# A change to a kernel

A Trainium2 kernel in raw Bass. Each change is traced through the code before it is run; then its result is given, and at the end why.

## The inputs

From the reference program:

~~~python
kernel_name = 'mk_dlrm_tower_d1_rec_r8_456d15'
~~~

The reference program's inputs, by name, type and shape:

~~~text
dense_ctx: float32 [2048, 16]
ids: int32 [2048, 39]
tbl_0: float32 [1000, 16]
tbl_1: float32 [1000, 16]
tbl_2: float32 [12500, 16]
tbl_3: float32 [1000, 16]
tbl_4: float32 [12500, 16]
tbl_5: float32 [1250, 16]
tbl_6: float32 [1000, 16]
tbl_7: float32 [12500, 16]
tbl_8: float32 [1000, 16]
tbl_9: float32 [125000, 16]
tbl_10: float32 [125000, 16]
tbl_11: float32 [12500, 16]
tbl_12: float32 [12500, 16]
tbl_13: float32 [125000, 16]
tbl_14: float32 [125000, 16]
tbl_15: float32 [125000, 16]
tbl_16: float32 [1250, 16]
tbl_17: float32 [1000, 16]
tbl_18: float32 [12500, 16]
tbl_19: float32 [12500, 16]
tbl_20: float32 [1000, 16]
tbl_21: float32 [1250, 16]
tbl_22: float32 [125000, 16]
tbl_23: float32 [1250, 16]
tbl_24: float32 [1250, 16]
tbl_25: float32 [12500, 16]
tbl_26: float32 [1000, 16]
tbl_27: float32 [125000, 16]
tbl_28: float32 [125000, 16]
tbl_29: float32 [1000, 16]
tbl_30: float32 [125000, 16]
tbl_31: float32 [125000, 16]
tbl_32: float32 [1250, 16]
tbl_33: float32 [1250, 16]
tbl_34: float32 [1000, 16]
tbl_35: float32 [125000, 16]
tbl_36: float32 [1000, 16]
tbl_37: float32 [125000, 16]
tbl_38: float32 [1000, 16]
W_top1: float32 [208, 512]
b_top1: float32 [512]
W_top2: float32 [512, 256]
b_top2: float32 [256]
W_top3: float32 [256, 1]
L0_rec_W0: float32 [128, 1521]
L0_rec_b0: float32 [128]
L0_rec_W1: float32 [128, 2496]
L0_rec_b1: float32 [128]
~~~

## The kernel

This version passes the check below. Parts that the changes do not touch are left out, as marked.

~~~python
from collections import namedtuple
from contextlib import ExitStack
import concourse.bass as bass
import numpy as np
from concourse import mybir
F32 = mybir.dt.float32
F32R = mybir.dt.float32r
I32 = mybir.dt.int32
ALU = mybir.AluOpType
ACT = mybir.ActivationFunctionType
AX_X = mybir.AxisListType.X
P = 128
B, F, D = 2048, 39, 16
H1, OUT = 64, 128
TILES = B // P
HALVES = 2
DH = D // HALVES
COLS = P * DH
BANK = 512
NBANK = COLS // BANK
GROUPS = 3
P0 = GROUPS * F
SHIFT_BASE_STEP = [(0, 1), (3, 1), (6, 1), (0, 0), (17, 0)]
NX = len(SHIFT_BASE_STEP)
X_ORDER = (3, 0, 1, 2, 4)
LEFT = (NX, NX)
LEFT_SHIFTS = (18, 19)
LEFT_ROWS = 32
HALF = P // NBANK
assert LEFT_ROWS * len(LEFT_SHIFTS) == HALF
SPARE = F - LEFT_ROWS
SPARE_FROM = {0: LEFT_ROWS, 3: (LEFT_ROWS + LEFT_SHIFTS[0]) % F, 4: (LEFT_ROWS + LEFT_SHIFTS[1]) % F}
SPARE_PAIRS = ((0, 3), (0, 4))
ROWS0 = P0 + SPARE
LANDED = {j: 16 * (1 + (j in SPARE_FROM)) for j in range(NX)}
LEFT_LANDED = 16 * 2 * NBANK
XROWS = max([b + s * (GROUPS - 1) + F for b, s in SHIFT_BASE_STEP] + [LEFT_ROWS + s for s in LEFT_SHIFTS]
            + [f + SPARE for f in SPARE_FROM.values()])
XD = F * D
PIECES = -(-XD // P)
LAST_PIECE = XD - (PIECES - 1) * P
# ... lines 42 to 68 stand in the diff
UNITS1 = [[(0, j), (1, j), (2, j)] for j in range(RY)] + [[(3, j), (4, j)] for j in range(RY)]
SPLIT_AT0, SPLIT_AT1 = (), (0, 2, 4, 6)
MOST = 3
S_FREE = ((1, 0, 2), NBANK * 4), ((4, 3), NBANK * 8)
# ... lines 73 to 75 left out
STEPS0, STEPS1 = steps_of(UNITS0, SPLIT_AT0), steps_of(UNITS1, SPLIT_AT1)
def parts(unit):
    return (tuple(range(NBANK)),) if len(unit) * NBANK <= MOST else tuple((q,) for q in range(NBANK))
def granules(steps):
# ... lines 80 to 85 stand in the diff
SPLIT_AT = (0, 3, 6, 0, 3, 5, 7, 3)
WT1_USED, FEAT_USED = 4, 1
HID1, HID2 = 512, 256
M1, M2 = HID1 // P, HID2 // P
QB = B // BANK
TILES_PER_Q = TILES // QB
EMBS, IDS = 2, 3
Count = namedtuple("Count", "units plains splits")
def size(steps):
    formed = granules(steps)
# ... lines 96 to 107 left out
C0, C1 = size(STEPS0), size(STEPS1)
PROLOGUE = Count(0, 0, 0)
L0_ODD = C0
L1_EVEN = plus(C0, C0)
L0_EVEN = L1_LAST = plus(C0, C0, C1)
# ... lines 113 to 116 left out
def before(i, turn):
    return Count(*(i * per + at for per, at in zip(PER_TILE, turn)))
def products_of(steps, split):
    return sorted(pair for step in steps for pair in (step[0] if split else step[1]) or ())
PLAIN0 = products_of(STEPS0, False)
PLAIN1, SPLIT1 = products_of(STEPS1, False), products_of(STEPS1, True)
def interaction_kernel(nc, *, dense_t, ids, hot_ids, hot_tables, hot_counts, tables, w0_plain, b0, w1_plain, w1_split, b1,
                       wt1, bt1, wt2, bt2, wt3, ident, out):
    with ExitStack() as ctx:
        def sb(name, shape, dt=F32):
            return ctx.enter_context(nc.sbuf_tensor(name, shape, dt))
        def ps(name, shape):
            return ctx.enter_context(nc.psum_tensor(name, shape, F32))
        def sem(name):
            return ctx.enter_context(nc.semaphore(name))
        x_dram = nc.dram_tensor("x_rows", [TILES, XD + AGAIN * P, P], F32, kind="Internal").ap()
# ... lines 133 to 135 left out
        x_stage = sb("x_stage", [P, PIECES, P])
        head_tiles = sb("x_tiles", [P, NX, COLS])
        x_tiles = head_tiles[0:P0]
        x_rows0 = head_tiles[0:ROWS0]
        left_tiles = sb("left_tiles", [P, 2, BANK])
        s_tiles = sb("s_tiles", [P, RX, COLS])
        t_tiles = sb("t_tiles", [P, HALVES, RY, COLS])
        unit_ring = sb("unit_ring", [P, NUNIT, MOST, BANK])
        high_ring = sb("high_ring", [P, SPLIT_BANKS, BANK], F32R)
        low_ring = sb("low_ring", [P, SPLIT_BANKS, BANK], F32R)
        hidden = sb("hidden", [H1, COLS])
        direct0 = sb("direct0", [P, COLS])
        direct1 = sb("direct1", [P, HALVES, COLS])
        w0_sb = sb("w0_sb", [P, len(PLAIN0), OUT])
        w1_sb = sb("w1_sb", [P, len(PLAIN1), OUT])
        w1_high = sb("w1_high", [P, len(SPLIT1), OUT], F32R)
        w1_low = sb("w1_low", [P, len(SPLIT1), OUT], F32R)
        b0_sb = sb("b0_sb", [P, 1])
# ... lines 154 to 159 stand in the diff
        bt2_sb = sb("bt2_sb", [P, M2])
# ... lines 161 to 175 stand in the diff
        w1_split_in = direct1[:].rearrange("p h c -> p (h c)")[:, 0:len(SPLIT1) * OUT]
        w1_split_in = w1_split_in.rearrange("p (n c) -> p n c", c=OUT)
        wt1_sb = head_tiles[:, 0, :].rearrange("p (a c) -> p a c", c=HID1)
# ... lines 179 to 187 left out
        h1_high, h1_low = (flat[:, H1_AT:FEAT_AT].rearrange("p (m c) -> p m c", c=BANK)
                           for flat in (highs_flat, lows_flat))
        wt2_high, wt2_low = (part[:].rearrange("p n c -> p (n c)")[:, 0:M1 * HID2]
# ... lines 191 to 203 stand in the diff
        gathered = [sem(f"gathered{n}") for n in range(EMBS)]
        gather_begun = sem("gather_begun")
# ... lines 206 to 213 stand in the diff
        hot_written = sem("hot_written")
        transpose_begun = sem("transpose_begun")
        weights_summed = sem("weights_summed")
        weights_high = sem("weights_high")
        weights_split = sem("weights_split")
        feat_zeroed = sem("feat_zeroed")
        dense_in = sem("dense_in")
        x_transposed = sem("x_transposed")
        x_staged = sem("x_staged")
# ... lines 223 to 228 stand in the diff
        highs_formed = sem("highs_formed")
        lows_formed = sem("lows_formed")
        plains_used = sem("plains_used")
        splits_used = sem("splits_used")
        hidden_ready = sem("hidden_ready")
        l0_evacuated = sem("l0_evacuated")
        l1_evacuated = sem("l1_evacuated")
# ... lines 236 to 253 left out
        y_ready = sem("y_ready")
        y_out = sem("y_out")
        consts = ((ident_sb, ident), (w0_plain_in, w0_plain), (b0_sb, b0),
# ... lines 257 to 263 stand in the diff
            rows = x_dram[i]
            return bass.AP(rows.tensor, rows.offset + base * (D * P) + h * COLS,
                           [[D * P, F], [step * D * P, GROUPS], [1, COLS]])
        def spare_view(i, h, j):
            rows = x_dram[i]
            return bass.AP(rows.tensor, rows.offset + SPARE_FROM[j] * (D * P) + h * COLS,
                           [[D * P, SPARE], [1, COLS]])
        def left_view(i, h, side, q):
            rows = x_dram[i]
            shift, apart = ((0, 0), (LEFT_SHIFTS[0], LEFT_SHIFTS[1] - LEFT_SHIFTS[0]))[side]
            return bass.AP(rows.tensor, rows.offset + shift * (D * P) + h * COLS + q * BANK,
                           [[D * P, LEFT_ROWS], [apart * D * P, len(LEFT_SHIFTS)], [1, BANK]])
        def s_view(i, h, k):
            rows = x_dram[i]
            return bass.AP(rows.tensor, rows.offset + k * (D * P) + h * COLS,
                           [[0, UY], [RX * D * P, VX], [1, COLS]])
        def t_view(j):
            return hidden[j:H1:RY, :].unsqueeze(1).broadcast_to([UY, VX, COLS])
# ... lines 282 to 293 stand in the diff
                    return x_dram[i, line:line + (count - 1) * P + lines].rearrange("(t p) b -> p t b", p=lines)
                whole, again = to(0, PIECES - 1), to(XD, AGAIN)
                last = to((PIECES - 1) * P, 1, LAST_PIECE)
                sp.wait_ge(x_staged, i + 1)
# ... lines 298 to 331 stand in the diff
                spares = {j: spare_view(i, h, j) for j in SPARE_FROM}
                lefts = [(side, q, left_view(i, h, side, q)) for q in reversed(range(NBANK)) for side in range(2)]
                if last_use is not None:
                    sp.wait_ge(units_formed, last_use)
                sp.wait_ge(x_written, written)
                for side, q, view in lefts:
                    sp.dma_start(left_tiles[q * HALF:(q + 1) * HALF, side, :], view).then_inc(left_loaded, 16)
                for j in X_ORDER:
# ... lines 340 to 345 stand in the diff
                    if turn is not None:
                        sp.wait_ge(units_formed, before(done, turn).units + formed)
                    for k in ks:
                        sp.dma_start(s_tiles[:, k, :], views[k]).then_inc(s_loaded[k], 16)
            def load_t(i, h):
# ... lines 351 to 363 stand in the diff
                load_x(i + 1, 0, before(i, L1_EVEN).units)
                if not first:
                    load_t(i, 1)
                load_s(i, 1, i, L1_EVEN)
                load_x(i + 1, 1, before(i, L1_ODD).units)
                load_t(i + 1, 0)
                load_s(i + 1, 0, i, L1_ODD)
# ... lines 371 to 376 left out
            sp.wait_ge(units_formed, before(TILES - 1, L1_EVEN).units)
            sp.dma_start(wt1_sb, wt1).then_inc(head_weights_in, 16)
            sp.dma_start(wt2_sb, wt2).then_inc(head_weights_in, 16)
            sp.wait_ge(y_ready, 1)
# ... lines 381 to 383 left out
        def _(pool):
# ... lines 385 to 392 left out
            for i in range(TILES):
                if i >= EMBS:
                    pool.wait_ge(x_transposed, i - EMBS + 1)
# ... lines 396 to 401 left out
        def _(pe):
            def transpose_x(rows):
                pe.sem_inc(transpose_begun, 1)
                for t in range(PIECES):
                    lines = P if t < PIECES - 1 else LAST_PIECE
                    last = nc.tensor.transpose(ps_x[0:lines, t * P:(t + 1) * P], rows[:, t * P:t * P + lines],
                                               ident_sb[:])
# ... lines 409 to 428 stand in the diff
            def left_part(acc, slot, first):
                weights = w0_sb[:, PLAIN0.index(LEFT), :]
                for q in range(NBANK):
                    rows = slice(q * HALF, (q + 1) * HALF)
# ... lines 433 to 435 left out
            def plain(acc, granule, weights, order, slot, rows, first, last):
                unit, banks, _ = granule
# ... lines 438 to 447 left out
            def split(acc, granule, high, low, order, at, last):
                unit, (q,), _ = granule
                for n, pair in enumerate(unit):
                    passes = ((high, high_ring), (low, high_ring), (high, low_ring))
                    for m, (weights, ring) in enumerate(passes):
                        mm = nc.tensor.matmul(acc[:, q * BANK:(q + 1) * BANK], weights[:, order.index(pair), :],
# ... lines 454 to 460 stand in the diff
                    end = step == len(steps) - 1
                    part = granules([(split_unit, plain_unit)])
                    of_split = [n for n, granule in enumerate(part) if granule[2]]
                    of_plain = [n for n, granule in enumerate(part) if not granule[2]]
                    begun = splits
                    def plain_part(n, last):
                        pe.wait_ge(units_formed, done.units + (formed + n + 1))
                        plain(acc, part[n], whole, orders[0], (turn.units + formed + n) % NUNIT, rows,
                              step == 0, last)
                    def split_part(n, last):
                        pe.wait_ge(lows_formed, done.splits + (begun + n + 1))
                        split(acc, part[n], high, low, orders[1], SPLIT_AT[begun + n], last)
                    if not of_split:
                        for n in of_plain:
                            plain_part(n, end)
                    elif end and split_first:
                        for n in of_split:
                            split_part(n, False)
                        for n in of_plain:
                            plain_part(n, True)
                    else:
                        for n, m in zip(of_plain, of_split):
                            plain_part(n, False)
# ... lines 484 to 512 stand in the diff
            def next_x(i, n, count):
                pe.wait_ge(x_staged, i)
# ... lines 515 to 527 stand in the diff
                    layer1_odd(i)
            i = TILES - 1
            layer0_odd(i)
            layer1_even(i)
# ... lines 532 to 566 left out
            pe.wait_ge(x_staged, TILES)
            head1(0)
            pe.wait_ge(l0_evacuated, TILES * HALVES)
            pe.wait_ge(l1_evacuated, TILES * HALVES + 1)
# ... lines 571 to 577 left out
        def _(act):
            def stage_x(i):
                act.wait_ge(x_transposed, i + 1)
                whole = (PIECES - 1) * P
                nc.scalar.activation(x_stage[:, 0:PIECES - 1, :].rearrange("p t b -> p (t b)"), ps_x[:, 0:whole],
                                     ACT.Copy)
# ... lines 584 to 603 stand in the diff
                act.wait_ge(x_transposed, 1)
                nc.scalar.activation(x_stage[:, 0:FIRST_PIECES - 1, :].rearrange("p t b -> p (t b)"),
                                     ps_x[:, 0:whole], ACT.Copy)
                nc.scalar.activation(x_stage[0:FIRST_LAST, FIRST_PIECES - 1, :], ps_x[0:FIRST_LAST, whole:whole + P],
                                     ACT.Copy).then_inc(x_staged, 1)
            def highs1(i, turn, which):
                done = before(i, turn)
                for order, (formed, unit) in list(enumerate(split_granules(STEPS1)))[which]:
                    shared = shares_banks(order)
                    free = done.splits if shared is None else done.splits + (shared + 1)
                    at = slice(SPLIT_AT[order], SPLIT_AT[order] + len(unit))
                    act.wait_ge(units_formed, done.units + formed)
                    if not isinstance(free, int) or free > 0:
                        act.wait_ge(splits_used, free)
                    nc.scalar.activation(high_ring[:, at, :],
                                         unit_ring[:, (turn.units + formed - 1) % NUNIT, 0:len(unit), :],
                                         ACT.Copy).then_inc(highs_formed, 1)
            def move_sums0(i):
                act.wait_ge(sums0, i + 1)
                nc.scalar.activation(feat_b[H1:P, bass.ds(i * P, P)], direct0_sums[0:H1, :],
                                     ACT.Copy).then_inc(sums0_moved, 1)
            def evacuate0(i, turn, tile, h):
                for j in range(RY):
                    if h == 1:
                        act.wait_ge(t_loaded[0][j], (tile + 1) * 16)
# ... lines 629 to 638 stand in the diff
                    act.wait_ge(plains_used, before(i, turn).plains + C1.plains)
                else:
                    act.wait_ge(splits_used, before(i, turn).splits + C1.splits)
                if h == 0 and not (isinstance(i, int) and i == 0):
                    act.wait_ge(sums1, i)
                nc.scalar.activation(direct1[:].rearrange("p h c -> p (h c)").rearrange("p (b d) -> p d b", d=D)[:, h * DH:(h + 1) * DH, :], ps_1[:].rearrange("p (d b) -> p d b", d=DH),
                                     ACT.Relu, bias=b1_sb[:]).then_inc(l1_evacuated, 1)
# ... lines 646 to 677 stand in the diff
            evacuate0(i, L0_ODD, i, 1)
            highs1(i, L1_EVEN, slice(AHEAD, None))
# ... lines 680 to 682 left out
            def feat_highs(q):
# ... lines 684 to 689 left out
                for kt, feat in enumerate((feat_a, feat_b)):
                    nc.scalar.activation(feat_high[:, kt, :], feat[:, q * BANK:(q + 1) * BANK],
                                         ACT.Copy).then_inc(feat_highs_formed, 1)
# ... lines 693 to 703 left out
            def take2(q):
                act.wait_ge(h1_used, M1 * (q + 1))
                for m in range(M2):
                    nc.scalar.activation(h2_sb[:, q, m, :], head_banks[M1 + m], ACT.Relu,
                                         bias=bt2_sb[:, m:m + 1]).then_inc(h2_ready, 1)
# ... lines 709 to 711 left out
            nc.scalar.activation(wt1_high, wt1_sb, ACT.Copy).then_inc(wt1_high_ready, 1)
            feat_highs(0)
            act.wait_ge(splits_used, ALL.splits)
            nc.scalar.activation(wt2_high, wt2_sb, ACT.Copy).then_inc(wt2_high_ready, 1)
            evacuate1(i, L1_LAST, 1)
            for q in range(QB):
                take1(q)
                if q + 1 < QB:
                    feat_highs(q + 1)
# ... lines 721 to 733 stand in the diff
                        one = tiles[:, indices[0], cols].unsqueeze(1)
                        return one.broadcast_to([one.shape[0], len(indices), BANK])
                    return tiles[:, indices[0]:indices[-1] + 1, cols]
                nc.vector.tensor_tensor(out[:, 0:len(unit) * len(banks), :], operand(left, [a for a, _ in unit]),
                                        operand(right, [b for _, b in unit]), ALU.mult).then_inc(units_formed, 1)
            def layer(steps, rows, left, right, done, turn, previous, arrived, between=()):
                recent = kinds(previous)
                plains = splits = formed = lows = 0
                def slot_free():
                    last = recent[-NUNIT:]
                    if len(last) < NUNIT:
                        return
                    if last[0]:
                        dve.wait_ge(lows_formed, done.splits + (splits - sum(last[1:])))
                    else:
                        dve.wait_ge(plains_used, done.plains + (plains - (NUNIT - 1 - sum(last[1:]))))
                for step, (split_unit, plain_unit) in enumerate(steps):
                    whole = []
                    for granule in granules([(split_unit, plain_unit)]):
                        unit, _, is_split = granule
                        arrived(unit)
# ... lines 755 to 761 stand in the diff
                        recent.append(is_split)
                        if is_split:
# ... lines 764 to 767 left out
                        if whole:
                            at = slice(SPLIT_AT[lows], SPLIT_AT[lows] + len(split_unit))
                            dve.wait_ge(highs_formed, done.splits + (lows + 1))
# ... lines 771 to 774 left out
                    if step >= REDUCE_AT and step - REDUCE_AT < len(between):
                        for work in between[step - REDUCE_AT]:
# ... lines 777 to 790 stand in the diff
                    for k, j in unit:
                        if ("s", k) not in waited:
                            dve.wait_ge(s_loaded[k], (i * HALVES + h + 1) * 16)
                        if ("t", j) not in waited:
                            dve.wait_ge(t_loaded[h][j], (i + 1) * 16)
                        waited.update((("s", k), ("t", j)))
                layer(STEPS1, P, s_tiles, t_tiles[:, h], before(i, turn), turn, previous,
                      arrived, between)
            def sum0(i):
                dve.wait_ge(l0_evacuated, i * HALVES + 2)
# ... lines 801 to 805 left out
            def sum1(i):
                dve.wait_ge(l1_evacuated, i * HALVES + 3)
# ... lines 808 to 813 left out
            def join_sums0(i):
                dve.wait_ge(sums0_moved, i + 1)
                own = feat_b[H1:P, bass.ds(i * P, P)]
# ... lines 817 to 832 stand in the diff
            dve.wait_ge(consts_in, CONSTS_LANDED)
            nc.vector.tensor_tensor(w0_sb[:], w0_plain_in[:, 0], w0_plain_in[:, 1], ALU.add).then_inc(weights_summed, 1)
# ... lines 835 to 879 left out
    base, step = SHIFT_BASE_STEP[j]
# ... lines 881 to 924 left out
    hot = order[POOLED:]
# ... lines 926 to 965 left out
~~~

## The check

Each version is built for the chip and then run in the instruction-level simulator with its race detector on. The run must end, and the outputs must be finite and agree with the reference within bounds. A version can fail by a data race, a semaphore race, a deadlock, NaN or inf, wrong values, a read of memory that it has not written, or a refusal by the build. The simulator fills memory that was never written with NaN and refuses most reads of bytes that still belong to an earlier tile.

## Change 1, to the kernel above

~~~diff
--- before.py
+++ after.py
@@ -42,27 +42,28 @@
 AGAIN = -(-(XROWS - F) * D // P)
 assert 0 < AGAIN < PIECES
 X_WRITES = 3
-ROWS_OF = {1000: (125, 8), 1250: (125, 10)}
 HOT_ROWS = 125
-HOT = (1000, 1000, 1000, 1250)
+HOT = ((1000, 4), (1000, 4), (1000, 4), (1250, 4), (1250, 3))
 SIDE = 4
-POOLED = F - SIDE * len(HOT)
+HOT_CHUNKS = [v // HOT_ROWS for v, _ in HOT]
+HOT_SIDES = [sides for _, sides in HOT]
+HOT_FIELDS = sum(HOT_SIDES)
+HOT_AT = [sum(HOT_SIDES[:m]) for m in range(len(HOT))]
+HOT_TABLE_AT = [sum(c * n * D for c, n in zip(HOT_CHUNKS[:m], HOT_SIDES)) for m in range(len(HOT))]
+HOT_TABLES = sum(c * n * D for c, n in zip(HOT_CHUNKS, HOT_SIDES))
+HOT_COUNTS = sorted(set(HOT_CHUNKS))
+HOT_COUNT_AT = {c: sum(HOT_COUNTS[:n]) for n, c in enumerate(HOT_COUNTS)}
+HOT_BATCHES = ((0, 3), (3, 5))
+POOLED = F - HOT_FIELDS
 FIRST_PIECES = -(-POOLED * D // P)
 FIRST_LAST = POOLED * D - (FIRST_PIECES - 1) * P
+POOLED_AGAIN = min(XROWS - F, POOLED) * D
 HOT_AGAIN = max(0, -(-(XROWS - F - POOLED) // SIDE))
-HOT_CHUNKS = [ROWS_OF[v][1] for v in HOT]
-HOT_TABLE_AT = [sum(SIDE * c * D for c in HOT_CHUNKS[:m]) for m in range(len(HOT))]
-HOT_TABLES = sum(SIDE * c * D for c in HOT_CHUNKS)
-HOT_COUNTS = sorted(set(HOT_CHUNKS))
-HOT_COUNT_AT = {c: sum(HOT_COUNTS[:n]) for n, c in enumerate(HOT_COUNTS)}
-HOT_FIELDS = SIDE * len(HOT)
-HOT_BATCH = 2
-POOLED_AGAIN = min(XROWS - F, POOLED) * D
-assert all(v == rows * c for v, (rows, c) in ROWS_OF.items()) and len(HOT) == 2 * HOT_BATCH
+assert all(v == HOT_ROWS * c for (v, _), c in zip(HOT, HOT_CHUNKS)) and HOT_AGAIN <= HOT_BATCHES[0][1]
 def field_order(sizes):
     hot = []
-    for v in HOT:
-        hot += [f for f in range(F) if sizes[f] == v and f not in hot][:SIDE]
+    for v, sides in HOT:
+        hot += [f for f in range(F) if sizes[f] == v and f not in hot][:sides]
     return [f for f in range(F) if f not in hot] + hot
 RY, RX, UY, VX = 4, 5, 16, 8
 UNITS0 = [[LEFT], [(0, 3), (1, 3), (2, 3)], [(0, 4), (1, 4), (2, 4)]]
@@ -80,6 +81,7 @@
     return [(unit, banks, split) for first, second in steps for unit, split in ((first, True), (second, False))
             if unit is not None for banks in parts(unit)]
 REDUCE_AT = 1
+FIRST_HOOK = 1
 AHEAD = NBANK
 NUNIT = 6
 SPLIT_BANKS = 9
@@ -154,6 +156,8 @@
         b1_sb = sb("b1_sb", [P, 1])
         feat_a = sb("feat_a", [P, B])
         feat_b = sb("feat_b", [P, B])
+        spare_head, spare_right = t_tiles[:, 1], feat_a[:, 0:COLS]
+        spare_lefts = feat_a[:, COLS:2 * COLS].rearrange("p (a c) -> p a c", c=BANK)
         direct0_sums = sb("direct0_sums", [P, P])
         wt3_sb = sb("wt3_sb", [P, M2])
         bt1_sb = sb("bt1_sb", [P, M1])
@@ -161,15 +165,16 @@
         units_flat = unit_ring[:].rearrange("p g n c -> p (g n c)")
         room = t_tiles[0:HOT_ROWS].rearrange("p h j c -> p (h j c)")
         hot_tables_sb = room[:, 0:HOT_TABLES]
-        hot_ids_sb = room[:, HOT_TABLES:HOT_TABLES + HOT_FIELDS * P].bitcast(I32)
-        hot_numbers = room[:, HOT_TABLES + HOT_FIELDS * P:HOT_TABLES + 2 * HOT_FIELDS * P]
-        counts_at = HOT_TABLES + 2 * HOT_FIELDS * P
-        hot_counts_sb = room[:, counts_at:counts_at + sum(HOT_COUNTS)]
+        hot_counts_sb = room[:, HOT_TABLES:HOT_TABLES + sum(HOT_COUNTS)]
+        hot_row = t_tiles[0:1, 1].rearrange("p j c -> p (j c)")[:, 0:HOT_FIELDS * P]
+        assert HOT_TABLES + sum(HOT_COUNTS) <= RY * COLS and HOT_FIELDS * P + HOT_ROWS <= RY * COLS
+        hot_ids_sb = units_flat[0:1, 12 * BANK:12 * BANK + HOT_FIELDS * P].bitcast(I32)
+        ones_sb = t_tiles[0:1, 1].rearrange("p j c -> p (j c)")[:, HOT_FIELDS * P:HOT_FIELDS * P + HOT_ROWS]
         s_room, x_room = (tiles[0:HOT_ROWS].rearrange("p k c -> p (k c)") for tiles in (s_tiles, head_tiles))
         unit_room = units_flat[0:HOT_ROWS, 4 * BANK:]
-        assert ROWS0 <= HOT_ROWS and SIDE * HOT_CHUNKS[1] * P >= COLS * (NX - 1)
-        one_hot = [part[:, 0:SIDE * c * P].rearrange("p (g c b) -> p g c b", g=SIDE, b=P)
-                   for part, c in zip((s_room, x_room, unit_room, s_room), HOT_CHUNKS)]
+        assert ROWS0 <= HOT_ROWS and HOT_SIDES[1] * HOT_CHUNKS[1] * P >= COLS * (NX - 1)
+        one_hot = [part[:, 0:n * c * P].rearrange("p (g c b) -> p g c b", g=n, b=P)
+                   for part, c, n in zip((s_room, x_room, unit_room, s_room, x_room), HOT_CHUNKS, HOT_SIDES)]
         hot_stage = direct0[:, 0:len(HOT) * P]
         highs_flat, lows_flat = (ring[:].rearrange("p n c -> p (n c)") for ring in (high_ring, low_ring))
         w0_plain_in = units_flat[:, 0:2 * len(PLAIN0) * OUT].rearrange("p (o n c) -> p o n c", o=2, c=OUT)
@@ -191,13 +196,14 @@
                              .rearrange("p (a c) -> p a c", c=HID2) for part in (w1_high, w1_low))
         y_rows = direct0[:, 0:BANK]
         y_sb = direct0[0:P:P // QB, 0:BANK]
-        ps_x = ps("ps_x", [P, HALVES * COLS])
-        ps_0 = ps("ps_0", [P, COLS])
+        ps_x = ps("ps_x", [P, COLS])
+        ps_0 = [ps(f"ps_0{h}", [P, COLS]) for h in range(HALVES)]
         ps_1 = ps("ps_1", [P, COLS])
-        hot_count_ps = ps_1[0:HOT_ROWS, 0:sum(HOT_COUNTS)]
-        hot_ps = [ps_0[:, n * BANK:n * BANK + HOT_BATCH * P] for n in range(2)]
         head_banks = [acc[:, q * BANK:(q + 1) * BANK]
-                      for acc in (ps_x[:, 0:COLS], ps_x[:, COLS:], ps_0, ps_1) for q in range(2)]
+                      for acc in (ps_x, ps_0[0], ps_0[1], ps_1) for q in range(2)]
+        hot_numbers = [acc[0:HOT_ROWS, q * BANK:q * BANK + n * P]
+                       for (acc, q), n in zip(((ps_x, 0), (ps_x, 1), (ps_0[1], 0), (ps_0[1], 1), (ps_1, 0)), HOT_SIDES)]
+        hot_ps = [ps_0[0][:, n * BANK:n * BANK + (end - begin) * P] for n, (begin, end) in enumerate(HOT_BATCHES)]
         consts_in = sem("consts_in")
         first_ids_in = sem("first_ids_in")
         ids_in = sem("ids_in")
@@ -206,8 +212,9 @@
         hot_ids_in = sem("hot_ids_in")
         hot_tables_in = sem("hot_tables_in")
         hot_counts_in = sem("hot_counts_in")
-        hot_counts_ready = sem("hot_counts_ready")
-        hot_numbers_ready = sem("hot_numbers_ready")
+        hot_row_ready = sem("hot_row_ready")
+        ones_ready = sem("ones_ready")
+        hot_spread = sem("hot_spread")
         hot_formed = sem("hot_formed")
         hot_taken = sem("hot_taken")
         hot_staged = sem("hot_staged")
@@ -223,6 +230,8 @@
         x_written = sem("x_written")
         x_loaded = [sem(f"x_loaded{j}") for j in range(NX)]
         left_loaded = sem("left_loaded")
+        second_x = [sem(f"second_x{j}") for j in range(NX)]
+        second_left = sem("second_left")
         s_loaded = [sem(f"s_loaded{k}") for k in range(RX)]
         t_loaded = [[sem(f"t_loaded{h}_{j}") for j in range(RY)] for h in range(HALVES)]
         units_formed = sem("units_formed")
@@ -257,7 +266,7 @@
                   (w1_split_in, w1_split), (w1_sb, w1_plain), (b1_sb, b1), (wt3_sb, wt3), (bt1_sb, bt1),
                   (bt2_sb, bt2))
         CONSTS_LANDED = 16 * len(consts)
-        HOT_WRITTEN = 16 * (2 * SIDE + SIDE * -(-HOT_AGAIN // HOT_BATCH) + 1)
+        HOT_WRITTEN = 16 * (len(HOT_BATCHES) * SIDE + (SIDE if HOT_AGAIN > 0 else 0) + 1)
         block = ctx.enter_context(nc.Block())
         def x_view(i, h, j):
             base, step = SHIFT_BASE_STEP[j]
@@ -282,12 +291,12 @@
         @block.sync
         def _(sp):
             sp.dma_start(ids_ring[:, 0, :], ids[0]).then_inc(first_ids_in, 16)
+            sp.dma_start(hot_ids_sb, hot_ids).then_inc(hot_ids_in, 16)
             sp.dma_start(hot_counts_sb, hot_counts).then_inc(hot_counts_in, 16)
-            sp.dma_start(hot_ids_sb, bass.AP(hot_ids.tensor, hot_ids.offset, [[0, HOT_ROWS], [1, HOT_FIELDS * P]]))\
-                .then_inc(hot_ids_in, 16)
+            sp.dma_start(hot_tables_sb, hot_tables).then_inc(hot_tables_in, 16)
             for dst, src in consts:
                 sp.dma_start(dst[:], src).then_inc(consts_in, 16)
-            sp.wait_ge(feat_zeroed, 1)
+            sp.wait_ge(feat_zeroed, 2)
             sp.dma_start(feat_b[0:D, :], dense_t).then_inc(dense_in, 16)
             def write_x(i):
                 def to(line, count, lines=P):
@@ -298,34 +307,6 @@
                 sp.dma_start(whole, x_stage[:, 0:PIECES - 1, :]).then_inc(x_written, 16)
                 sp.dma_start(last, x_stage[0:LAST_PIECE, PIECES - 1:PIECES, :]).then_inc(x_written, 16)
                 sp.dma_start(again, x_stage[:, 0:AGAIN, :]).then_inc(x_written, 16)
-            def hot_lines(line, count):
-                rows = x_dram[0]
-                return bass.AP(rows.tensor, rows.offset + line * P, [[P, D], [SIDE * D * P, count], [1, P]])
-            def write_hot(batch):
-                first = batch * HOT_BATCH
-                sp.wait_ge(hot_staged, batch + 1)
-                for g in range(SIDE):
-                    rows = hot_stage[g * 32:g * 32 + D].rearrange("d (m b) -> d m b", b=P)
-                    at = (POOLED + first * SIDE + g) * D
-                    sp.dma_start(hot_lines(at, HOT_BATCH), rows[:, first:first + HOT_BATCH, :])\
-                        .then_inc(hot_written, 16)
-                    again = min(HOT_BATCH, HOT_AGAIN - first)
-                    if again > 0:
-                        sp.dma_start(hot_lines(XD + at, again), rows[:, first:first + again, :])\
-                            .then_inc(hot_written, 16)
-            def write_first_x():
-                def to(line, count, lines=P):
-                    return x_dram[0, line:line + (count - 1) * P + lines].rearrange("(t p) b -> p t b", p=lines)
-                whole, whole_again = FIRST_PIECES - 1, POOLED_AGAIN // P
-                sp.wait_ge(x_staged, 1)
-                sp.dma_start(to(0, whole), x_stage[:, 0:whole, :]).then_inc(x_written, 16)
-                sp.dma_start(to(whole * P, 1, FIRST_LAST), x_stage[0:FIRST_LAST, whole:whole + 1, :])\
-                    .then_inc(x_written, 16)
-                sp.dma_start(to(XD, whole_again), x_stage[:, 0:whole_again, :]).then_inc(x_written, 16)
-                rest = POOLED_AGAIN - whole_again * P
-                sp.dma_start(to(XD + whole_again * P, 1, rest), x_stage[0:rest, whole_again:whole_again + 1, :])\
-                    .then_inc(hot_written, 16)
-                sp.wait_ge(hot_written, HOT_WRITTEN)
             def load_x(i, h, last_use=None):
                 written = i * (16 * X_WRITES) + 16 * X_WRITES
                 views = [x_view(i, h, j) for j in range(NX)]
@@ -340,6 +321,29 @@
                     sp.dma_start(x_tiles[:, j, :], views[j]).then_inc(x_loaded[j], 16)
                     if j in SPARE_FROM:
                         sp.dma_start(head_tiles[P0:ROWS0, j, :], spares[j]).then_inc(x_loaded[j], 16)
+            def write_first_x():
+                def to(line, count, lines=P):
+                    return x_dram[0, line:line + (count - 1) * P + lines].rearrange("(t p) b -> p t b", p=lines)
+                whole, whole_again = FIRST_PIECES - 1, POOLED_AGAIN // P
+                sp.wait_ge(x_staged, 1)
+                sp.dma_start(to(0, whole), x_stage[:, 0:whole, :]).then_inc(x_written, 16)
+                sp.dma_start(to(whole * P, 1, FIRST_LAST), x_stage[0:FIRST_LAST, whole:whole + 1, :])\
+                    .then_inc(x_written, 16)
+                sp.dma_start(to(XD, whole_again), x_stage[:, 0:whole_again, :]).then_inc(x_written, 16)
+                rest = POOLED_AGAIN - whole_again * P
+                sp.dma_start(to(XD + whole_again * P, 1, rest), x_stage[0:rest, whole_again:whole_again + 1, :])\
+                    .then_inc(hot_written, 16)
+                sp.wait_ge(hot_written, HOT_WRITTEN)
+            def load_second_x():
+                for q in range(NBANK):
+                    for side in range(2):
+                        sp.dma_start(spare_lefts[q * HALF:(q + 1) * HALF, side, :], left_view(0, 1, side, q))\
+                            .then_inc(second_left, 16)
+                for j in X_ORDER:
+                    tile = spare_right if j == NX - 1 else spare_head[:, j, :]
+                    sp.dma_start(tile[0:P0, :], x_view(0, 1, j)).then_inc(second_x[j], 16)
+                    if j in SPARE_FROM:
+                        sp.dma_start(tile[P0:ROWS0, :], spare_view(0, 1, j)).then_inc(second_x[j], 16)
             def load_s(i, h, done=None, turn=None):
                 views = [s_view(i, h, k) for k in range(RX)]
                 for ks, formed in S_FREE:
@@ -351,13 +355,12 @@
                 sp.wait_ge(hidden_ready, 2 * i + h + 1)
                 for j in range(RY):
                     sp.dma_start(t_tiles[:, h, j, :], t_view(j)).then_inc(t_loaded[h][j], 16)
-            for batch in range(2):
-                write_hot(batch)
             write_first_x()
             load_x(0, 0)
+            load_second_x()
             load_s(0, 0)
-            load_x(0, 1, C0.units)
             load_t(0, 0)
+            sp.wait_ge(units_formed, L1_EVEN.units)
             load_t(0, 1)
             def tile(i, first=False):
                 write_x(i + 1)
@@ -409,20 +412,30 @@
                 last.then_inc(x_transposed, 1)
             def transpose_first(rows):
                 pe.sem_inc(transpose_begun, 1)
+                pe.wait_ge(hot_formed, HOT_AT[2])
                 for t in range(FIRST_PIECES):
                     lines = P if t < FIRST_PIECES - 1 else FIRST_LAST
                     last = nc.tensor.transpose(ps_x[0:lines, t * P:(t + 1) * P], rows[:, t * P:t * P + lines],
                                                ident_sb[:])
                 last.then_inc(x_transposed, 1)
+            def spread_ids():
+                pe.wait_ge(ones_ready, 1)
+                for m, sides in enumerate(HOT_SIDES):
+                    if m in (0, 2):
+                        pe.wait_ge(hot_row_ready, m // 2 + 1)
+                    nc.tensor.matmul(hot_numbers[m], ones_sb, hot_row[:, HOT_AT[m] * P:(HOT_AT[m] + sides) * P],
+                                     start=True, stop=True).then_inc(hot_spread, 1)
             def take_hot():
                 pe.wait_ge(hot_tables_in, 16)
-                for m, chunks in enumerate(HOT_CHUNKS):
-                    pe.wait_ge(hot_formed, SIDE * (m + 1))
-                    out = hot_ps[m // HOT_BATCH][:, m % HOT_BATCH * P:(m % HOT_BATCH + 1) * P]
-                    part = hot_tables_sb[:, HOT_TABLE_AT[m]:HOT_TABLE_AT[m] + SIDE * chunks * D]
-                    part = part.rearrange("p (g c d) -> p g c d", g=SIDE, d=D)
+                for m, (chunks, sides) in enumerate(zip(HOT_CHUNKS, HOT_SIDES)):
+                    pe.wait_ge(hot_formed, HOT_AT[m] + sides)
+                    batch = next(n for n, (begin, end) in enumerate(HOT_BATCHES) if begin <= m < end)
+                    at = m - HOT_BATCHES[batch][0]
+                    out = hot_ps[batch][:, at * P:(at + 1) * P]
+                    part = hot_tables_sb[:, HOT_TABLE_AT[m]:HOT_TABLE_AT[m] + sides * chunks * D]
+                    part = part.rearrange("p (g c d) -> p g c d", g=sides, d=D)
                     for c in range(chunks):
-                        for g in range(SIDE):
+                        for g in range(sides):
                             mm = nc.tensor.matmul(out[g * 32:g * 32 + D, :], part[:, g, c, :], one_hot[m][:, g, c, :],
                                                   start=(c == 0), stop=(c == chunks - 1))
                     mm.then_inc(hot_taken, 1)
@@ -454,7 +467,7 @@
                                               ring[:, at + n, :], start=False,
                                               stop=(last and n == len(unit) - 1 and m == 2))
                 mm.then_inc(splits_used, 1)
-            def layer(acc, steps, rows, weights, orders, done, turn, split_first=False, hook=None):
+            def layer(acc, steps, rows, weights, orders, done, turn, split_first=False, hook=None, hook_at=0):
                 whole, high, low = weights
                 splits = formed = 0
                 for step, (split_unit, plain_unit) in enumerate(steps):
@@ -484,29 +497,31 @@
                             split_part(m, end)
                     formed += len(part)
                     splits += len(of_split)
-                    if step == 0 and hook is not None:
+                    if step == hook_at and hook is not None:
                         hook()
-            def layer0(i, turn):
-                layer(ps_0, STEPS0, ROWS0, (w0_sb, None, None), (PLAIN0, None), before(i, turn), turn)
-            def layer1(i, turn, split_first=False, hook=None):
+            def layer0(i, turn, h):
+                layer(ps_0[h], STEPS0, ROWS0, (w0_sb, None, None), (PLAIN0, None), before(i, turn), turn)
+            def layer1(i, turn, split_first=False, hook=None, hook_at=0):
                 layer(ps_1, STEPS1, P, (w1_sb, w1_high, w1_low), (PLAIN1, SPLIT1), before(i, turn), turn,
-                      split_first, hook)
+                      split_first, hook, hook_at)
+            spread_ids()
             take_hot()
             pe.wait_ge(consts_in, CONSTS_LANDED)
             pe.wait_ge(gathered[0], 16 * POOLED)
             transpose_first(emb[0])
             pe.wait_ge(weights_summed, 1)
             pe.wait_ge(weights_split, 1)
-            layer0(0, PROLOGUE)
+            layer0(0, PROLOGUE, 0)
             def layer0_odd(i):
+                if not (isinstance(i, int) and i == 0):
+                    pe.wait_ge(l0_evacuated, i * HALVES)
+                layer0(i, L0_ODD, 1)
+            def layer1_even(i, hook=None, hook_at=0):
+                pe.wait_ge(l1_evacuated, i * HALVES + 1)
+                layer1(i, L1_EVEN, hook=hook, hook_at=hook_at)
+            def layer0_even(i):
                 pe.wait_ge(l0_evacuated, i * HALVES + 1)
-                layer0(i, L0_ODD)
-            def layer1_even(i, hook=None):
-                pe.wait_ge(l1_evacuated, i * HALVES + 1)
-                layer1(i, L1_EVEN, hook=hook)
-            def layer0_even(i):
-                pe.wait_ge(l0_evacuated, i * HALVES + 2)
-                layer0(i, L0_EVEN)
+                layer0(i, L0_EVEN, 0)
             def layer1_odd(i, turn=L1_ODD, split_first=False):
                 pe.wait_ge(l1_evacuated, i * HALVES + 2)
                 layer1(i, turn, split_first)
@@ -515,13 +530,23 @@
                 pe.wait_ge(gathered[n], count)
                 transpose_x(emb[n])
             layer0_odd(0)
-            layer1_even(0, hook=lambda: next_x(1, 1, 16 * F))
+            layer1_even(0, hook=lambda: next_x(1, 1, 16 * F), hook_at=FIRST_HOOK)
             layer0_even(0)
             layer1_odd(0)
-            with pe.Fori(0, (TILES - EMBS) // EMBS) as turn:
+            layer0_odd(1)
+            next_x(2, 0, 16 * (POOLED + F))
+            layer1_even(1)
+            layer0_even(1)
+            layer1_odd(1)
+            next_x(3, 1, 2 * 16 * F)
+            layer0_odd(2)
+            layer1_even(2)
+            layer0_even(2)
+            layer1_odd(2)
+            with pe.Fori(0, (TILES - 1 - 3) // EMBS) as turn:
                 for n in range(EMBS):
-                    i = turn * EMBS + (n + 1)
-                    next_x(i + 1, n, turn * (16 * F) + 16 * (F + (POOLED if n == 0 else F)))
+                    i = turn * EMBS + (n + 3)
+                    next_x(i + 1, n, turn * (16 * F) + 16 * (2 * F + (POOLED if n == 0 else F)))
                     layer0_odd(i)
                     layer1_even(i)
                     layer0_even(i)
@@ -584,20 +609,32 @@
                 nc.scalar.activation(x_stage[0:LAST_PIECE, PIECES - 1, :], ps_x[0:LAST_PIECE, whole:whole + P],
                                      ACT.Copy).then_inc(x_staged, 1)
             def prepare_hot():
-                act.dma_start(hot_tables_sb, hot_tables).then_inc(hot_tables_in, 16)
-                act.wait_ge(hot_counts_in, 16)
-                nc.scalar.activation(hot_count_ps, hot_counts_sb, ACT.Copy).then_inc(hot_counts_ready, 1)
                 act.wait_ge(hot_ids_in, 16)
-                part = HOT_FIELDS * P // 2
-                for n in range(2):
-                    nc.scalar.activation(hot_numbers[:, n * part:(n + 1) * part], hot_ids_sb[:, n * part:(n + 1) * part],
-                                         ACT.Copy).then_inc(hot_numbers_ready, 1)
+                middle = HOT_AT[2] * P
+                for part in (slice(0, middle), slice(middle, HOT_FIELDS * P)):
+                    nc.scalar.activation(hot_row[:, part], hot_ids_sb[:, part], ACT.Copy).then_inc(hot_row_ready, 1)
+            def write_hot(batch):
+                begin, end = HOT_BATCHES[batch]
+                act.wait_ge(hot_staged, batch + 1)
+                def lines(line, count):
+                    rows = x_dram[0]
+                    return bass.AP(rows.tensor, rows.offset + line * P, [[P, D], [SIDE * D * P, count], [1, P]])
+                for g in range(SIDE):
+                    rows = hot_stage[g * 32:g * 32 + D].rearrange("d (m b) -> d m b", b=P)
+                    count = sum(sides > g for sides in HOT_SIDES[begin:end])
+                    at = (POOLED + begin * SIDE + g) * D
+                    act.dma_start(lines(at, count), rows[:, begin:begin + count, :]).then_inc(hot_written, 16)
+                    if HOT_AGAIN > begin:
+                        act.dma_start(lines(XD + at, HOT_AGAIN), rows[:, begin:begin + HOT_AGAIN, :])\
+                            .then_inc(hot_written, 16)
             def stage_hot(batch):
-                act.wait_ge(hot_taken, HOT_BATCH * (batch + 1))
+                begin, end = HOT_BATCHES[batch]
+                act.wait_ge(hot_taken, end)
                 for g in range(SIDE):
                     rows = slice(g * 32, g * 32 + D)
-                    last = nc.scalar.activation(hot_stage[rows, batch * HOT_BATCH * P:(batch + 1) * HOT_BATCH * P],
-                                                hot_ps[batch][rows, :], ACT.Copy)
+                    count = sum(sides > g for sides in HOT_SIDES[begin:end])
+                    last = nc.scalar.activation(hot_stage[rows, begin * P:(begin + count) * P],
+                                                hot_ps[batch][rows, 0:count * P], ACT.Copy)
                 last.then_inc(hot_staged, 1)
             def stage_first():
                 whole = (FIRST_PIECES - 1) * P
@@ -629,10 +666,10 @@
                     elif not (isinstance(tile, int) and tile == 0):
                         act.wait_ge(t_loaded[1][j], tile * 16)
                 act.wait_ge(plains_used, before(i, turn).plains + C0.plains)
-                nc.scalar.activation(hidden[:], ps_0[0:H1, :], ACT.Relu, bias=b0_sb[0:H1]).then_inc(hidden_ready, 1)
+                nc.scalar.activation(hidden[:], ps_0[h][0:H1, :], ACT.Relu, bias=b0_sb[0:H1]).then_inc(hidden_ready, 1)
                 if h == 0 and not (isinstance(tile, int) and tile == 0):
                     act.wait_ge(sums0, tile)
-                nc.scalar.activation(direct0[h * H1:(h + 1) * H1, :].rearrange("p (b d) -> p d b", d=DH), ps_0[H1:P, :].rearrange("p (d b) -> p d b", d=DH),
+                nc.scalar.activation(direct0[h * H1:(h + 1) * H1, :].rearrange("p (b d) -> p d b", d=DH), ps_0[h][H1:P, :].rearrange("p (d b) -> p d b", d=DH),
                                      ACT.Relu, bias=b0_sb[H1:P]).then_inc(l0_evacuated, 1)
             def evacuate1(i, turn, h):
                 if turn == L1_LAST:
@@ -646,32 +683,36 @@
             act.sem_inc(l1_evacuated, 1)
             prepare_hot()
             stage_hot(0)
+            write_hot(0)
             act.wait_ge(consts_in, CONSTS_LANDED)
             nc.scalar.activation(w1_high[:], w1_split_in, ACT.Copy).then_inc(weights_high, 1)
             stage_hot(1)
+            write_hot(1)
             stage_first()
             evacuate0(0, PROLOGUE, 0, 0)
             def next_x(i):
                 act.wait_ge(x_written, i * (16 * X_WRITES))
-                if isinstance(i, int) and i == 1:
-                    act.wait_ge(hot_written, HOT_WRITTEN)
                 stage_x(i)
-            def tile(i, first=False):
-                if not first:
+            def tile(i, staged_at=None):
+                if staged_at is None:
                     next_x(i + 1)
                 highs1(i, L1_EVEN, slice(0, AHEAD))
                 evacuate0(i, L0_ODD, i, 1)
-                if first:
-                    next_x(1)
-                highs1(i, L1_EVEN, slice(AHEAD, None))
+                if staged_at is not None:
+                    highs1(i, L1_EVEN, slice(AHEAD, staged_at))
+                    if i == 0:
+                        act.wait_ge(hot_written, HOT_WRITTEN)
+                    next_x(i + 1)
+                highs1(i, L1_EVEN, slice(AHEAD if staged_at is None else staged_at, None))
                 move_sums0(i)
                 evacuate1(i, L1_EVEN, 0)
                 highs1(i, L1_ODD, slice(0, AHEAD))
                 evacuate0(i, L0_EVEN, i + 1, 0)
                 highs1(i, L1_ODD, slice(AHEAD, None))
                 evacuate1(i, L1_ODD, 1)
-            tile(0, first=True)
-            with act.Fori(1, TILES - 1) as i:
+            tile(0, staged_at=AHEAD * (FIRST_HOOK + 2))
+            tile(1, staged_at=AHEAD)
+            with act.Fori(2, TILES - 1) as i:
                 tile(i)
             i = TILES - 1
             highs1(i, L1_EVEN, slice(0, AHEAD))
@@ -721,13 +762,15 @@
                 take2(q)
         @block.vector
         def _(dve):
-            def form_left(slot):
-                nc.vector.tensor_tensor(unit_ring[:, slot, 0, :], left_tiles[:, 0, :], left_tiles[:, 1, :],
+            def form_left(slot, lefts):
+                nc.vector.tensor_tensor(unit_ring[:, slot, 0, :], lefts[:, 0, :], lefts[:, 1, :],
                                         ALU.mult).then_inc(units_formed, 1)
             def form(out, granule, left, right):
                 unit, banks, _ = granule
                 cols = slice(banks[0] * BANK, (banks[-1] + 1) * BANK)
                 def operand(tiles, indices):
+                    if set(indices) == {NX - 1} and tiles is spare:
+                        return spare_right[0:ROWS0, cols].unsqueeze(1).broadcast_to([ROWS0, len(indices), BANK])
                     if len(indices) == 1:
                         return tiles[:, indices[0], cols].rearrange("p (q c) -> p q c", c=BANK)
                     if len(set(indices)) == 1:
@@ -755,7 +798,7 @@
                         slot_free()
                         slot = unit_ring[0:rows, (turn.units + formed) % NUNIT]
                         if unit == [LEFT]:
-                            form_left((turn.units + formed) % NUNIT)
+                            form_left((turn.units + formed) % NUNIT, spare_lefts if left is spare else left_tiles)
                         else:
                             form(slot, granule, left, right)
                         formed += 1
@@ -777,14 +820,24 @@
                             work()
             def layer0(i, turn, tile, h, previous=STEPS1):
                 waited = set()
+                first = isinstance(tile, int) and tile == 0
+                second = first and h == 1
+                nth = 1 if first else tile * HALVES + h
                 def arrived(unit):
                     if unit == [LEFT]:
-                        dve.wait_ge(left_loaded, (tile * HALVES + h + 1) * LEFT_LANDED)
+                        if second:
+                            dve.wait_ge(second_left, LEFT_LANDED)
+                        else:
+                            dve.wait_ge(left_loaded, nth * LEFT_LANDED)
                         return
                     for j in sorted({j for pair in unit for j in pair} - waited):
-                        dve.wait_ge(x_loaded[j], (tile * HALVES + h + 1) * LANDED[j])
+                        if second:
+                            dve.wait_ge(second_x[j], LANDED[j])
+                        else:
+                            dve.wait_ge(x_loaded[j], nth * LANDED[j])
                         waited.add(j)
-                layer(STEPS0, ROWS0, x_rows0, x_rows0, before(i, turn), turn, previous, arrived)
+                tiles = spare if second else x_rows0
+                layer(STEPS0, ROWS0, tiles, tiles, before(i, turn), turn, previous, arrived)
             def layer1(i, turn, h, between=(), previous=STEPS1 + STEPS0):
                 waited = set()
                 def arrived(unit):
@@ -817,16 +870,19 @@
                 nc.vector.tensor_tensor(own, own, direct0_sums[H1:P, :], ALU.add).then_inc(sums0_joined, 1)
             def joins_of(i):
                 return ((lambda: join_sums0(i),),)
+            spare = spare_head[0:ROWS0]
+            first, last = (f(set(range(NX)) - set(SPARE_FROM)) for f in (min, max))
+            nc.vector.memset(ones_sb, 1.0).then_inc(ones_ready, 1)
+            nc.vector.memset(spare_head[P0 // 32 * 32:P, first:last + 1, :], 0.0).then_inc(feat_zeroed, 1)
             nc.vector.memset(feat_b[0:H1, :], 0.0).then_inc(feat_zeroed, 1)
-            dve.wait_ge(hot_counts_ready, 1)
-            for m, chunks in enumerate(HOT_CHUNKS):
-                counts = hot_count_ps[:, HOT_COUNT_AT[chunks]:HOT_COUNT_AT[chunks] + chunks]
-                dve.wait_ge(hot_numbers_ready, m // HOT_BATCH + 1)
-                if m == 3:
-                    dve.wait_ge(hot_taken, 1)
-                for g in range(SIDE):
-                    at = (m * SIDE + g) * P
-                    number = hot_numbers[:, at:at + P].unsqueeze(1)
+            dve.wait_ge(hot_counts_in, 16)
+            for m, (chunks, sides) in enumerate(zip(HOT_CHUNKS, HOT_SIDES)):
+                counts = hot_counts_sb[:, HOT_COUNT_AT[chunks]:HOT_COUNT_AT[chunks] + chunks]
+                dve.wait_ge(hot_spread, m + 1)
+                if m >= 3:
+                    dve.wait_ge(hot_taken, m - 2)
+                for g in range(sides):
+                    number = hot_numbers[m][:, g * P:(g + 1) * P].unsqueeze(1)
                     nc.vector.tensor_tensor(one_hot[m][:, g, :, :], number.broadcast_to([HOT_ROWS, chunks, P]),
                                             counts.unsqueeze(2).broadcast_to([HOT_ROWS, chunks, P]),
                                             ALU.is_equal).then_inc(hot_formed, 1)
~~~

### Trace

1. Hunks in order.
   - Constants: `HOT` becomes five tables with sides 4,4,4,4,3. `HOT_BATCHES` replaces `HOT_BATCH`.
   - `FIRST_HOOK = 1` is added.
   - Aliases: `spare_head` is `t_tiles` half 1. `spare_right` and `spare_lefts` lie in `feat_a`. `hot_row` and `ones_sb` lie in partition 0 of `t_tiles` half 1. The ids lie in `unit_ring`.
   - PSUM: `ps_x` shrinks to 2 banks, `ps_0` becomes two 2-bank tensors, and `head_banks` and `hot_numbers` are remapped.
   - Semaphores `hot_row_ready`, `ones_ready`, `hot_spread`, `second_x`, `second_left` replace two old ones.
   - SP: hot writes leave, `load_second_x` enters, and a units wait guards `load_t(0, 1)`.
   - PE: `spread_ids`, per-half accumulators, new `l0_evacuated` counts, later first hook, peeled tiles 1 and 2.
   - ACT: hot row conversion, hot writes, `staged_at`.
   - DVE: spare operands, `nth`, memsets, one-hot inputs.

2. Constants. `HOT_FIELDS` = 19, `POOLED` = 20, `FIRST_PIECES` = 3, `FIRST_LAST` = 64. `XROWS` = 17+39 = 56, so `POOLED_AGAIN` = 17*16 = 272 and `HOT_AGAIN` = 0. `HOT_WRITTEN` = 16*(8+0+1) = 144. ACT issues 4 DMAs per batch and SP one for `rest` = 16 lines: nine DMAs, 144. The counts agree.

3. DRAM coverage for tile 0. Pooled lines 0..319 come from `to(0, 2)` and the 64-line piece. Batch 0 starts at field 20+g with count 3, covering 20..31. Batch 1 starts at 32+g: count 2 for g = 0..2, count 1 for g = 3, covering 32..38. The repeat, lines 624..895, is 256+16 lines. No row is missing or written twice.

4. Hot SBUF overlap. The tables take 3*512+640+480 = 2656 columns and the counts 18, so 2674 of half 0's 4096. `hot_row` takes 2432 and ones 125, so 2557 of half 1. `one_hot[2]` occupies `units_flat` 2048..6143, ids 6144..8575 of 9216, and `w0_plain_in` has 7 products, 1792 columns. All are disjoint. `one_hot[3]` needs 5120 columns in `s_room`, exactly 5*1024, and waits for `hot_taken` 1. `one_hot[4]` needs 3840 in `x_room` and waits for 2, the end of table 1's use.

5. Spreading ids. ACT waits `hot_ids_in`, writes columns 0..1023, then the rest. PE waits `hot_row_ready` 1 at m = 0 and 2 at m = 2; m = 1 ends at column 1024. The ones are awaited by `ones_ready`. Each fp32 output has at most 512 columns, one bank. Integers below 1250 multiplied by 1.0 are exact in fp32.
   The DVE compare takes one PSUM operand and one SBUF operand. The Trainium skill's PSUM page allows one tensor input from PSUM.

6. Could PSUM banks collide? Numbers are in `ps_x` banks 0 and 1, `ps_0[1]` banks 0 and 1, and `ps_1` bank 0. `hot_ps` uses `ps_0[0]`, bank 0 for 384 columns and bank 1 for 256. DVE reads a number bank only after `hot_spread` m+1, while PE writes others. ACT reads batch 0 in bank 0 while PE fills bank 1. `transpose_first` writes `ps_x` after every `hot_formed` wait in `take_hot`.
   Within a table each g is its own 32-partition quadrant, so the inner g loop does not clear another open group's bits. For m = 4, g = 3 is neither written nor read, since `count` is 1 there.

7. Reuse of the hot buffers. SP loads after `sp.wait_ge(hot_written, HOT_WRITTEN)`. That follows `hot_staged` 2, `hot_taken` 5, all `hot_formed`, all `hot_spread`. Thus x, s, half 1 and the ids have no live reader. ACT's first evacuation into `direct0` follows `plains_used`, which follows units formed from those loads, so the hot DMAs have read `hot_stage`.

8. Are spare bytes all written? Tiles 0, 3, 4 receive rows 0..116 and 117..123. Tiles 1 and 2 receive only 0..116; the memset covers partitions 96..127 of `first` = 1 to `last` = 2. It is ordered by `sp.wait_ge(feat_zeroed, 2)` before the DMAs overwrite 96..116. `spare_lefts` gets 64 rows for each q and both sides: four DMAs, 64 = `LEFT_LANDED`. `second_x` reaches 32 or 16, as `LANDED` asks.
   For the index-4 unit, `tiles is spare` holds because the same object is passed; the shape is [124,3,512], as `parts` cuts the three-pair unit by bank.

9. Overwriting the spares. `load_t(0, 1)` follows `sp.wait_ge(units_formed, L1_EVEN.units)`, 10 units of 5+5, both layer 0 passes. `feat_a` is later the feature buffer; the body of `sum1` is left out, but its wait `l1_evacuated` ≥ 3 comes after those reads. Normal loads then start at tile 1: `nth` = 2 for (1,0), 3 for (1,1), 31 for (15,1), matching the omitted second ordinary load.

10. Accumulators. Evacuation counts are 1 for (0,0), 2 for (0,1), 3 for (1,0). `layer0_odd(i)` needs the old half 1, count 2i. `layer0_even(i)` needs half 0 of tile i, count 2i+1. Both are awaited; `layer0_odd(0)` follows DVE's reads of `hot_numbers` through the units.
    Head: `head1(0)` comes before the `l0_evacuated` 32 wait, and its four banks now plausibly include `ps_0[0]`. Is tile 15's half 0 read by then? `layer1_even(15)` waits `l1_evacuated` 31, incremented by ACT's `evacuate1` of tile 14, which stands after `evacuate0(14, L0_EVEN, 15, 0)` on ACT's FIFO queue. That closes it.

11. Deadlock at the moved hook. ACT forms highs 0..5 before `next_x(1)`. Granule 5 sits at bank 5, size 2, sharing bank 6 with granule 2, so it needs `splits_used` 3 beyond the base. Granule 2 belongs to step 1, and PE's hook runs after step 1. Step 2's slots free with PE's step 0 and the lows of step 1. The hook itself needs only `x_staged` 1 and the gather. SP stands in `write_x(1)` meanwhile, but x, s and both t loads for this phase were issued earlier. No cycle.
    `sum0(0)`, if placed between steps, needs `l0_evacuated` 2; ACT reaches that after highs 0 and 1, with `t_loaded[0]` already issued.

12. Peeled tiles. Tile 1: PE transposes x 2 after `layer0_odd(1)`; ACT runs highs 0,1, the evacuation, an empty slice, then `next_x(2)`, waiting `x_written` 96, reached by `write_x(1)`. Gather counts: `16*(POOLED+F)` for x 2, `2*16*F` for x 3; loop turn 0 gives `16*(2F+POOLED)` for x 4 and `16*3F` for x 5. The loop has 6 turns, i = 3..14, and the last transposes x 15. ACT's `next_x(1)` also waits 144 on `hot_written`, so the `rest` DMA has left `x_stage`.

13. The host layout of tables and ids is left out, so whether it follows uneven sides is not visible. Every printed dependency closes. The riskiest new access is the second x set in `t_tiles` half 1 and `feat_a`, closed by the `hot_written` wait before it and, after it, by `sp.wait_ge(units_formed, L1_EVEN.units)` for `t_tiles` half 1 and by the wait in `sum1` for `feat_a`. The forecast is a pass.

Verdict before the run: it passes the check (chance of passing: 84 in 100).

### Result

The version passed the check.

## Why change 1 passed

A near version read memory that it had not written, or went out of bounds:

~~~text
RuntimeError: Attempt to read data for sbuf tensor t_tiles (id: 14) accessed memory that's partially uninitialized
~~~

From that version to this one:

~~~diff
--- before.py
+++ after.py
@@ -297,5 +297,5 @@
             for dst, src in consts:
                 sp.dma_start(dst[:], src).then_inc(consts_in, 16)
-            sp.wait_ge(feat_zeroed, 1)
+            sp.wait_ge(feat_zeroed, 2)
             sp.dma_start(feat_b[0:D, :], dense_t).then_inc(dense_in, 16)
             def write_x(i):
@@ -872,5 +872,7 @@
                 return ((lambda: join_sums0(i),),)
             spare = spare_head[0:ROWS0]
+            first, last = (f(set(range(NX)) - set(SPARE_FROM)) for f in (min, max))
             nc.vector.memset(ones_sb, 1.0).then_inc(ones_ready, 1)
+            nc.vector.memset(spare_head[P0 // 32 * 32:P, first:last + 1, :], 0.0).then_inc(feat_zeroed, 1)
             nc.vector.memset(feat_b[0:H1, :], 0.0).then_inc(feat_zeroed, 1)
             dve.wait_ge(hot_counts_in, 16)
~~~

The easiest place to break is the second x set. `tiles = spare if second else x_rows0` makes layer 0 read `ROWS0` = 124 partitions of `spare_head`. For j = 1 and 2, `load_second_x` writes only `tile[0:P0, :]`, partitions 0..116, because `SPARE_FROM` holds only 0, 3 and 4. Partitions 117..123 of those two tiles need another writer.

That writer is the memset of `spare_head[P0 // 32 * 32:P, first:last + 1, :]`, partitions 96..127 of j = 1..2. `sp.wait_ge(feat_zeroed, 2)` counts both memsets, so the x DMAs that rewrite 96..116 come afterwards.

The near version has neither the memset nor the count of 2. Its message names `t_tiles` as partially uninitialized; likely the reader is the unit multiplying indices 0, 1, 2 by 3. The message does not name the instruction.

The ordinary set reads the same extra rows but is protected: `one_hot[1]` lies in `x_room` and fills 125 partitions of 4*8*128 = 4096 columns, which are tiles 0..3. The assert on `COLS * (NX - 1)` keeps that true. Moving half 1 into `t_tiles` lost that filler.

The deciding rule comes from the check and the message: a version can fail by a read of bytes never written. Stale rows on a chip: not run.

The trace in hindsight. The forecast was right. Step 8 decided it: it found that tiles 1 and 2 receive only rows 0..116, gave the memset as writer of the rest, and ordered it by `sp.wait_ge(feat_zeroed, 2)`. The recounts agree: 144 for `hot_written`, 2674 and 2557 columns, 10 units before `load_t(0, 1)`, `staged_at` 6, six loop turns.

Step 13 named the reuse waits as the riskiest place rather than the uninitialized rows of step 8. Steps 9, 10 and 11 lean partly on left-out bodies (`sum1`, `head1`, `steps_of`), and step 13 left the host layout open. The result settles these for the simulated run only.

To carry over. When a tile set is moved to new memory and its reads span more partitions than its loads write, find who filled the extra partitions in the old place, then check for a writer in the new place and its order against the loads.
